# Sliding-window two-layer convolution with residual, then batch-normalised self-attention, sixteen images

A Trainium2 kernel in raw Bass, and a series of changes to it. Each change is traced through the code, then its result is given.

For each of 16 images, SP loads shifted channel windows of the padded input into 19 slices of `windows`, and the tensor engine runs `hidden_main` and `hidden_shared` into PSUM banks 0 to 5. An image takes eight slots, one for each of four groups and two pixel halves. In each slot the scalar engine applies relu into `hidden`, the tensor engine's `dx` multiplies by the second weights, and the vector engine's `sum_x1` adds bias and input into `x1`. The image is then split into high and low parts, projected to theta, phi and g, scored, put through a softmax, attended and added back to `x1`, which SP stores by quarters. Every engine runs its own instruction stream, and counting semaphores, most of which grow from image to image, order the reads and writes between them.

## The inputs

The reference program's inputs, by name, type and shape:

~~~text
x: float32 [16, 512, 32, 32]
L0_conv_w1: float32 [32, 64, 144]
L0_conv_b1: float32 [2048]
L0_conv_w2: float32 [32, 16, 64]
L0_conv_b2: float32 [512]
L1_conv_theta_w: float32 [128, 512]
L1_conv_theta_b: float32 [128]
L1_conv_phi_w: float32 [128, 512]
L1_conv_phi_b: float32 [128]
L1_conv_g_w: float32 [128, 512]
L1_conv_g_b: float32 [128]
L1_conv_w_w: float32 [512, 128]
L1_conv_w_b: float32 [512]
L1_conv_bn_gamma: float32 [512]
L1_conv_bn_beta: float32 [512]
L1_conv_bn_mean: float32 [512]
L1_conv_bn_var: float32 [512]
~~~

## The kernel

This version passes the check below.

~~~python
import concourse.bass as bass
from concourse import mybir
from contextlib import ExitStack
F32 = mybir.dt.float32
F32R = mybir.dt.float32r
ALU = mybir.AluOpType
ACT = mybir.ActivationFunctionType
AX = mybir.AxisListType
P = 128
BATCH, CHANNELS, SIDE = 16, 512, 32
PIXELS = SIDE * SIDE
PITCH = SIDE + 1
PADDED = PITCH * (SIDE + 2) + 2
BLOCKS = CHANNELS // P
HALF = PIXELS // 2
HALF_ROWS = SIDE // 2
HIDDEN, MODEL_CH, WINDOW = 64, 16, 144
MODELS = 32
PAIRS = MODELS // 2
GROUPS = BLOCKS
GROUP_PAIRS = PAIRS // GROUPS
SLOTS = 2 * GROUPS
SHIFTS = [(0, 0)] + [(r, c) for r in (-1, 0, 1) for c in (-1, 0, 1) if (r, c) != (0, 0)]
QBLOCKS = PIXELS // P
QUARTER = 2 * P
QUARTERS = PIXELS // QUARTER
ROWS_HELD = 4
BN_EPS = 1e-5
UNIT = 32
UNITS = CHANNELS // UNIT
PAIR_UNITS = 2 * WINDOW // UNIT
FIRST, SECOND = 0, 1
INSIDE_ONE = UNITS - P // UNIT
def offset(shift):
    dr, dc = SHIFTS[shift]
    return dr * PITCH + dc
def first_unit(p, which):
    return PAIR_UNITS * p + (0 if which == FIRST else 5)
def shared_unit(p):
    return PAIR_UNITS * p + 4
CROSSING = sorted(first_unit(p, which) for p in range(PAIRS) for which in (FIRST, SECOND)
                  if first_unit(p, which) % UNITS > INSIDE_ONE)
WINDOWS = INSIDE_ONE + 1 + len(CROSSING)
def window_of(unit):
    r = unit % UNITS
    return r if r <= INSIDE_ONE else INSIDE_ONE + 1 + CROSSING.index(unit)
def plain_of(unit):
    return unit % UNITS // 4 * 4
def window_dmas(w):
    return 1 if w <= INSIDE_ONE else 2
FIRST_READ = {}
LAST_GROUP = {}
for _g in range(GROUPS):
    for _q in range(GROUP_PAIRS):
        for _which in (FIRST, SECOND):
            _w = window_of(first_unit(GROUP_PAIRS * _g + _q, _which))
            FIRST_READ.setdefault(_w, (_g, "main", _q))
            LAST_GROUP[_w] = _g
    for _q in range(GROUP_PAIRS):
        _w = plain_of(shared_unit(GROUP_PAIRS * _g + _q))
        FIRST_READ.setdefault(_w, (_g, "shared", _q))
        LAST_GROUP[_w] = _g
for _g in range(GROUPS):
    LAST_GROUP[4 * _g] = max(LAST_GROUP[4 * _g], _g)
READ_ORDER = list(FIRST_READ)
def conv_attention(nc, x, w_mains, w_shareds, w2_pairs, proj_t, ww, per_channel, out):
    with ExitStack() as ctx:
        def sb(name, shape, dt=F32):
            return ctx.enter_context(nc.sbuf_tensor(name, shape, dt))
        def sem(name):
            return ctx.enter_context(nc.semaphore(name))
        windows = sb("windows", [P, WINDOWS, PADDED])
        x1 = sb("x1", [P, BLOCKS, PIXELS])
        x1_hi = sb("x1_hi", [P, BLOCKS, PIXELS], F32R)
        x1_lo = sb("x1_lo", [P, BLOCKS, PIXELS], F32R)
        hidden = sb("hidden", [P, GROUP_PAIRS, HALF])
        w_main = sb("w_main", [P, PAIRS, 2, HIDDEN])
        w_shared = sb("w_shared", [P, GROUPS, 2 * HIDDEN])
        w2s = sb("w2s", [P, PAIRS, 2 * MODEL_CH])
        wp_hi = sb("wp_hi", [P, 3, BLOCKS, P], F32R)
        wp_lo = sb("wp_lo", [P, 3, BLOCKS, P], F32R)
        ww_hi = sb("ww_hi", [P, CHANNELS], F32R)
        ww_lo = sb("ww_lo", [P, CHANNELS], F32R)
        arena = sb("arena", [P, 6 * PIXELS], F32R)
        probs = sb("probs", [P, 2, PIXELS])
        y_hi = sb("y_hi", [P, QUARTER], F32R)
        y_lo = sb("y_lo", [P, QUARTER], F32R)
        ident = sb("ident", [P, P])
        columns = sb("columns", [P, per_channel.shape[1]])
        b1s, b2s, pbs = columns[:, 0:16], columns[:, 16:20], columns[:, 20:23]
        bn = columns[:, 23:43].rearrange("p (v k) -> p v k", v=5)
        inv = sb("inv", [P, BLOCKS])
        shift = sb("shift", [P, BLOCKS])
        bn_a = sb("bn_a", [P, BLOCKS])
        bn_b = sb("bn_b", [P, BLOCKS])
        neg_max = sb("neg_max", [P, 2])
        row_sum = sb("row_sum", [P, ROWS_HELD])
        row_inv = sb("row_inv", [P, ROWS_HELD])
        def in_arena(at, blocks, cols):
            return arena[:, at * PIXELS:at * PIXELS + blocks * cols].rearrange("p (b c) -> p b c", b=blocks)
        tp_hi, tp_lo = in_arena(0, 2, PIXELS), in_arena(2, 2, PIXELS)
        g_hi, g_lo = in_arena(4, QBLOCKS, P), in_arena(5, QBLOCKS, P)
        pt_hi, pt_lo = (x1_lo[:, 2 * e:2 * e + 2, :].rearrange("p k n -> p (k n)").rearrange(
            "p (b c) -> p b c", b=QBLOCKS) for e in range(2))
        hidden_halves = hidden[:, :, :].rearrange("p q n -> p (q n)").rearrange("p (s n) -> p s n", s=2)
        softmax_rows = [probs[:, 0, :], probs[:, 1, :], hidden_halves[:, 0, :], hidden_halves[:, 1, :]]
        g_t = hidden_halves[:, 1, :]
        probs_flat = probs[:, :, :].rearrange("p e n -> p (e n)")
        wp_raw = probs_flat[:, 0:3 * BLOCKS * P].rearrange("p (w k o) -> p w k o", w=3, k=BLOCKS)
        ww_raw = probs_flat[:, 3 * BLOCKS * P:4 * BLOCKS * P].rearrange("p (k o) -> p k o", k=BLOCKS)
        ps = ctx.enter_context(nc.psum_tensor("ps", [P, 8, HALF], F32))
        HIDDEN_BANKS, BANK_T, BANK_Y, BANK_DX = 6, 4, 6, 7
        WB, GAMMA, BETA, MEAN, VAR = range(5)
        def hidden_bank(s, q):
            return (GROUP_PAIRS * s + q) % HIDDEN_BANKS
        def y_bank(j):
            return BANK_Y + j % 2
        def z_bank(j, v):
            return y_bank(j + 1 - v)
        score_banks = [ps[:, 0:2, :], ps[:, 2:4, :]]
        def shifted(image, shift_of, half):
            at = (1 + HALF_ROWS * half) * PITCH + 1 + offset(shift_of)
            return image[:, at:at + HALF_ROWS * PITCH].rearrange("p (h w) -> p h w", w=PITCH)[:, :, 0:SIDE]
        columns_loaded = sem("columns_loaded")
        w_main_loaded = [sem(f"w_main_loaded_{g}") for g in range(GROUPS)]
        w_shared_loaded = sem("w_shared_loaded")
        w2_loaded = sem("w2_loaded")
        w_l1_loaded = sem("w_l1_loaded")
        window_loaded = [sem(f"window_loaded_{w}") for w in range(WINDOWS)]
        ident_zero = sem("ident_zero")
        ident_ready = sem("ident_ready")
        wp_rounded = sem("wp_rounded")
        wp_split = sem("wp_split")
        bn_step = sem("bn_step")
        var_ready = sem("var_ready")
        std_ready = sem("std_ready")
        ww_scaled = sem("ww_scaled")
        ww_transposed = sem("ww_transposed")
        ww_rounded = sem("ww_rounded")
        ww_split = sem("ww_split")
        hidden_summed = sem("hidden_summed")
        hidden_ready = sem("hidden_ready")
        dx_summed = sem("dx_summed")
        x1_ready = sem("x1_ready")
        x1_rounded = sem("x1_rounded")
        x1_split = sem("x1_split")
        projected = sem("projected")
        proj_biased = sem("proj_biased")
        tp_split = sem("tp_split")
        scored = sem("scored")
        max_found = sem("max_found")
        exp_done = sem("exp_done")
        inv_done = sem("inv_done")
        normalized = sem("normalized")
        transposed = sem("transposed")
        t_rounded = sem("t_rounded")
        t_split = sem("t_split")
        y_summed = sem("y_summed")
        y_rounded = sem("y_rounded")
        y_split = sem("y_split")
        z_summed = sem("z_summed")
        out_added = sem("out_added")
        stored = [sem("stored_0"), sem("stored_1")]
        TH, PH, G = 0, 1, 2
        PROJECTIONS = [(0, TH, 2), (0, PH, 3), (1, PH, 6), (0, G, 4), (1, G, 5), (1, TH, 6)]
        def proj_step(half, w):
            return [p[:2] for p in PROJECTIONS].index((half, w))
        T_PER = 2 * (QBLOCKS + 1)
        SLOT_PAIRS = SLOTS * GROUP_PAIRS
        block = ctx.enter_context(nc.Block())
        @block.sync
        def _(sp):
            def load_window(n, w):
                if w <= INSIDE_ONE:
                    sp.dma_start(windows[:, w, :], x[n, w * UNIT:w * UNIT + P, :]).then_inc(window_loaded[w], 16)
                    return
                unit = CROSSING[w - INSIDE_ONE - 1]
                s, r = divmod(unit, UNITS)
                rows = (UNITS - r) * UNIT
                sp.dma_start(windows[0:rows, w, :], x[n, r * UNIT:CHANNELS, :]).then_inc(window_loaded[w], 16)
                delta = offset(s + 1) - offset(s)
                a, b = max(0, -delta), min(PADDED, PADDED - delta)
                sp.dma_start(windows[rows:P, w, a:b], x[n, 0:P - rows, a + delta:b + delta]
                             ).then_inc(window_loaded[w], 16)
            def load_freed(n, grp):
                sp.wait_ge(hidden_summed, ((n - 1) * SLOTS + 2 * grp + 2) * GROUP_PAIRS)
                for w in READ_ORDER:
                    if LAST_GROUP[w] == grp:
                        if w == 4 * grp:
                            sp.wait_ge(x1_ready, (n - 1) * SLOTS + 2 * grp + 2)
                        load_window(n, w)
            def store_quarter(n, j):
                sp.wait_ge(out_added, n * 8 + 2 * j + 2)
                sp.dma_start(out[n, :, j * QUARTER:(j + 1) * QUARTER].rearrange("(k p) n -> p k n", p=P),
                             x1[:, :, j * QUARTER:(j + 1) * QUARTER]).then_inc(stored[j // 2], 16)
            def batch(n, has_next, has_second):
                if has_next:
                    load_freed(n + 1, GROUPS - 1)
                for j in range(QUARTERS):
                    store_quarter(n, j)
                if has_second:
                    for grp in range(GROUPS - 1):
                        load_freed(n + 2, grp)
            def load_w_main(grp):
                pairs = slice(GROUP_PAIRS * grp, GROUP_PAIRS * (grp + 1))
                sp.dma_start(w_main[:, pairs, :, :], w_mains[:, pairs]).then_inc(w_main_loaded[grp], 16)
            load_w_main(0)
            for w in READ_ORDER:
                if FIRST_READ[w] == (0, "shared", 0):
                    sp.dma_start(w_shared[:, :, :], w_shareds).then_inc(w_shared_loaded, 16)
                    sp.dma_start(columns[:, :], per_channel).then_inc(columns_loaded, 16)
                if FIRST_READ[w][0] == 0:
                    load_window(0, w)
            sp.dma_start(w2s[:, :, :], w2_pairs).then_inc(w2_loaded, 16)
            for grp in range(1, GROUPS):
                load_w_main(grp)
                for w in READ_ORDER:
                    if FIRST_READ[w][0] == grp:
                        load_window(0, w)
            for w in range(3):
                sp.dma_start(wp_raw[:, w, :, :], proj_t[w].rearrange("(k p) o -> p k o", p=P)).then_inc(w_l1_loaded, 16)
            sp.dma_start(ww_raw, ww.rearrange("(k p) o -> p k o", p=P)).then_inc(w_l1_loaded, 16)
            for grp in range(GROUPS - 1):
                load_freed(1, grp)
            with sp.Fori(0, BATCH - 2) as n:
                batch(n, True, True)
            batch(BATCH - 2, True, False)
            batch(BATCH - 1, False, False)
            for s in stored:
                sp.wait_ge(s, 16 * 2 * BATCH)
        W_L1_DMAS = 4
        @block.tensor
        def _(pe):
            mm = nc.tensor.matmul
            def await_window(n, w, grp, kind, q):
                if FIRST_READ[w] == (grp, kind, q):
                    pe.wait_ge(window_loaded[w], (n + 1) * window_dmas(w) * 16)
            def await_bank(n, s, q):
                i = GROUP_PAIRS * s + q
                if i >= HIDDEN_BANKS:
                    pe.wait_ge(hidden_ready, n * SLOT_PAIRS + i - HIDDEN_BANKS + 1)
                elif not (isinstance(n, int) and n == 0):
                    if s == 0:
                        pe.wait_ge(exp_done, (n - 1) * QBLOCKS + QBLOCKS - 1 + q // 2)
                    elif q == 0:
                        pe.wait_ge(t_split, n * T_PER)
            def hidden_main(n, s, q):
                grp, half = divmod(s, 2)
                p = GROUP_PAIRS * grp + q
                await_bank(n, s, q)
                for which in (FIRST, SECOND):
                    unit = first_unit(p, which)
                    w = window_of(unit)
                    if half == 0:
                        await_window(n, w, grp, "main", q)
                    rows = slice(HIDDEN * which, HIDDEN * (which + 1))
                    mm(ps[rows, hidden_bank(s, q), :], w_main[:, p, which, :],
                       shifted(windows[:, w, :], unit // UNITS, half), start=True, stop=False, skip_group_check=True)
            def hidden_shared(n, s):
                grp, half = divmod(s, 2)
                if half == 0:
                    for q in range(GROUP_PAIRS):
                        await_window(n, plain_of(shared_unit(GROUP_PAIRS * grp + q)), grp, "shared", q)
                for q in range(GROUP_PAIRS):
                    unit = shared_unit(GROUP_PAIRS * grp + q)
                    rows = slice(UNIT * q, UNIT * (q + 1))
                    mm(ps[:, hidden_bank(s, q), :], w_shared[rows, grp, :],
                       shifted(windows[rows, plain_of(unit), :], unit // UNITS, half), start=False, stop=True,
                       skip_group_check=True).then_inc(hidden_summed, 1)
            def dx(n, s):
                pe.wait_ge(hidden_ready, n * SLOT_PAIRS + (s + 1) * GROUP_PAIRS)
                if s > 0:
                    pe.wait_ge(x1_ready, n * SLOTS + s)
                elif not (isinstance(n, int) and n == 0):
                    pe.wait_ge(out_added, n * 8)
                for q in range(GROUP_PAIRS):
                    last = mm(ps[32 * q:32 * q + 32, BANK_DX, :], w2s[:, s // 2 * GROUP_PAIRS + q, :],
                              hidden[:, q, :], start=True, stop=True)
                last.then_inc(dx_summed, 1)
            def project(n, half, w, blocks):
                step = proj_step(half, w)
                bank = ps[:, PROJECTIONS[step][2], :]
                cols = slice(half * HALF, (half + 1) * HALF)
                for k in blocks:
                    mm(bank, wp_hi[:, w, k, :], x1_hi[:, k, cols], start=(k == 0), stop=False)
                    mm(bank, wp_hi[:, w, k, :], x1_lo[:, k, cols], start=False, stop=False)
                    last = mm(bank, wp_lo[:, w, k, :], x1_hi[:, k, cols], start=False, stop=(k == BLOCKS - 1))
                if blocks[-1] == BLOCKS - 1:
                    last.then_inc(projected, 1)
            def scores(n, i):
                if i == 0:
                    pe.wait_ge(tp_split, n * 4 + 3)
                if i == QBLOCKS // 2:
                    pe.wait_ge(tp_split, n * 4 + 4)
                if i >= 2:
                    pe.wait_ge(exp_done, n * QBLOCKS + i - 1)
                rows = slice(i * P, (i + 1) * P)
                for half in range(2):
                    bank, cols = ps[:, 2 * (i % 2) + half, :], slice(half * HALF, (half + 1) * HALF)
                    mm(bank, tp_hi[:, TH, rows], tp_hi[:, PH, cols], start=True, stop=False)
                    mm(bank, tp_hi[:, TH, rows], tp_lo[:, PH, cols], start=False, stop=False)
                    last = mm(bank, tp_lo[:, TH, rows], tp_hi[:, PH, cols], start=False, stop=True)
                last.then_inc(scored, 1)
            def transpose(n, tau):
                for u in range(2):
                    if tau == 0:
                        src = g_t
                        if u == 0:
                            pe.wait_ge(proj_biased, n * 6 + 5)
                    else:
                        if u == 0:
                            pe.wait_ge(normalized, n * QBLOCKS + tau)
                        pe.wait_ge(t_split, n * T_PER + 2 * (tau - 1) + u + 1)
                        src = softmax_rows[(tau - 1) % ROWS_HELD]
                    for v in range(4):
                        c = (4 * u + v) * P
                        last = nc.tensor.transpose(ps[:, BANK_T + u, v * P:(v + 1) * P], src[:, c:c + P], ident[:, :])
                    last.then_inc(transposed, 1)
            def attend(n, j):
                if j > 0:
                    pe.wait_ge(out_added, n * 8 + 2 * j - 1)
                bank = ps[:, y_bank(j), 0:QUARTER]
                for m in range(QBLOCKS):
                    if m % 4 == 0:
                        pe.wait_ge(t_split, n * T_PER + 2 * (2 * j + 2) + m // 4 + 1)
                    mm(bank, g_hi[:, m, :], pt_hi[:, m, :], start=(m == 0), stop=False)
                    mm(bank, g_hi[:, m, :], pt_lo[:, m, :], start=False, stop=False)
                    last = mm(bank, g_lo[:, m, :], pt_hi[:, m, :], start=False, stop=(m == QBLOCKS - 1))
                last.then_inc(y_summed, 1)
            def output(n, j, v):
                if v == 0:
                    pe.wait_ge(y_rounded, n * QUARTERS + j + 1)
                    if j > 0:
                        pe.wait_ge(out_added, n * 8 + 2 * j)
                places = [ps[:, z_bank(j, v), e * QUARTER:(e + 1) * QUARTER] for e in range(2)]
                for e in range(2):
                    c = slice((2 * v + e) * P, (2 * v + e + 1) * P)
                    mm(places[e], ww_hi[:, c], y_hi[:, :], start=(e == 0), stop=False, skip_group_check=True)
                    mm(places[e], ww_lo[:, c], y_hi[:, :], start=False, stop=False, skip_group_check=True)
                if v == 0:
                    pe.wait_ge(y_split, n * QUARTERS + j + 1)
                for e in range(2):
                    c = slice((2 * v + e) * P, (2 * v + e + 1) * P)
                    last = mm(places[e], ww_hi[:, c], y_lo[:, :], start=False, stop=True, skip_group_check=True)
                last.then_inc(z_summed, 1)
            def end_slot(n, s):
                dx(n, s - 1)
                hidden_shared(n, s)
            def image_slot(n, s):
                for q in range(GROUP_PAIRS):
                    hidden_main(n, s, q)
                end_slot(n, s)
            def batch(n, has_next):
                early, late = range(BLOCKS - 1), range(BLOCKS - 1, BLOCKS)
                pe.wait_ge(x1_split, n * SLOTS + 2 * (BLOCKS - 2) + 1)
                project(n, 0, TH, early)
                project(n, 0, PH, early)
                dx(n, SLOTS - 1)
                pe.wait_ge(x1_split, n * SLOTS + SLOTS - 1)
                project(n, 0, TH, late)
                project(n, 0, PH, late)
                project(n, 1, PH, early)
                pe.wait_ge(x1_split, n * SLOTS + SLOTS)
                project(n, 1, PH, late)
                project(n, 0, G, range(BLOCKS))
                project(n, 1, G, range(BLOCKS))
                scores(n, 0)
                transpose(n, 0)
                scores(n, 1)
                project(n, 1, TH, range(BLOCKS))
                for i in range(QBLOCKS):
                    j = i // 2
                    if i % 2 == 0:
                        if i + 2 < QBLOCKS:
                            scores(n, i + 2)
                        elif has_next:
                            hidden_main(n + 1, 0, 0)
                            hidden_main(n + 1, 0, 1)
                        if j > 0:
                            attend(n, j - 1)
                        transpose(n, i + 1)
                    else:
                        if j > 0:
                            output(n, j - 1, 0)
                        if i + 2 < QBLOCKS:
                            scores(n, i + 2)
                        elif has_next:
                            hidden_main(n + 1, 0, 2)
                            hidden_main(n + 1, 0, 3)
                        transpose(n, i + 1)
                        if j > 0:
                            output(n, j - 1, 1)
                if has_next:
                    hidden_shared(n + 1, 0)
                attend(n, QUARTERS - 1)
                if has_next:
                    hidden_main(n + 1, 1, 0)
                    hidden_main(n + 1, 1, 1)
                output(n, QUARTERS - 1, 0)
                output(n, QUARTERS - 1, 1)
                if has_next:
                    hidden_main(n + 1, 1, 2)
                    hidden_main(n + 1, 1, 3)
                    end_slot(n + 1, 1)
                    for s in range(2, SLOTS):
                        image_slot(n + 1, s)
            pe.wait_ge(w_main_loaded[0], 16)
            for q in range(GROUP_PAIRS):
                hidden_main(0, 0, q)
            pe.wait_ge(w_shared_loaded, 16)
            hidden_shared(0, 0)
            pe.wait_ge(w2_loaded, 16)
            for s in range(1, SLOTS):
                if s % 2 == 0:
                    pe.wait_ge(w_main_loaded[s // 2], 16)
                image_slot(0, s)
            pe.wait_ge(ident_ready, 1)
            pe.wait_ge(ww_scaled, BLOCKS)
            for k in range(BLOCKS):
                last = nc.tensor.transpose(ps[:, BANK_Y, k * P:(k + 1) * P], ww_raw[:, k, :], ident[:, :])
            last.then_inc(ww_transposed, 1)
            pe.wait_ge(wp_split, 1)
            pe.wait_ge(ww_split, 1)
            with pe.Fori(0, BATCH - 1) as n:
                batch(n, True)
            batch(BATCH - 1, False)
        @block.scalar
        def _(act):
            activation = nc.scalar.activation
            def relu(n, s, q):
                act.wait_ge(hidden_summed, (n * SLOTS + s) * GROUP_PAIRS + q + 1)
                column = s // 2 * GROUP_PAIRS + q
                activation(hidden[:, q, :], ps[:, hidden_bank(s, q), :], ACT.Relu,
                           bias=b1s[:, column:column + 1]).then_inc(hidden_ready, 1)
            def round_x1(n, s):
                grp, half = divmod(s, 2)
                act.wait_ge(x1_ready, n * SLOTS + s + 1)
                cols = slice(half * HALF, (half + 1) * HALF)
                nc.scalar.copy(x1_hi[:, grp, cols], x1[:, grp, cols]).then_inc(x1_rounded, 1)
            def bias_projection(n, half, w):
                step = proj_step(half, w)
                act.wait_ge(projected, n * 6 + step + 1)
                cols = slice(half * HALF, (half + 1) * HALF)
                dst = g_t[:, cols] if w == G else tp_hi[:, w, cols]
                activation(dst, ps[:, PROJECTIONS[step][2], :], ACT.Identity,
                           bias=pbs[:, w:w + 1]).then_inc(proj_biased, 1)
            def exp_rows(n, i):
                act.wait_ge(max_found, n * QBLOCKS + i + 1)
                if i >= ROWS_HELD:
                    act.wait_ge(transposed, n * T_PER + 2 * (i - ROWS_HELD) + 4)
                e = slice(i % ROWS_HELD, i % ROWS_HELD + 1)
                activation(softmax_rows[i % ROWS_HELD], score_banks[i % 2], ACT.Exp,
                           bias=neg_max[:, i % 2:i % 2 + 1], accum_out=row_sum[:, e]).then_inc(exp_done, 1)
            def round_transposed(n, tau):
                for u in range(2):
                    act.wait_ge(transposed, n * T_PER + 2 * tau + u + 1)
                    src = ps[:, BANK_T + u, :].rearrange("p (m n) -> p m n", m=4)
                    if tau == 0:
                        dst = g_hi[:, 4 * u:4 * u + 4, :]
                    else:
                        if u == 0 and tau >= 3 and tau % 2 == 1:
                            act.wait_ge(y_summed, n * QUARTERS + (tau - 1) // 2)
                        c = (tau - 1) % 2 * P
                        dst = pt_hi[:, 4 * u:4 * u + 4, c:c + P]
                    nc.scalar.copy(dst, src).then_inc(t_rounded, 1)
            def round_y(n, j):
                act.wait_ge(y_summed, n * QUARTERS + j + 1)
                if j > 0:
                    act.wait_ge(z_summed, n * 8 + 2 * j)
                nc.scalar.copy(y_hi[:, :], ps[:, y_bank(j), 0:QUARTER]).then_inc(y_rounded, 1)
            def image_slot(n, s):
                for q in range(GROUP_PAIRS):
                    relu(n, s, q)
                round_x1(n, s - 1)
            def batch(n, has_next):
                bias_projection(n, 0, TH)
                bias_projection(n, 0, PH)
                round_x1(n, SLOTS - 1)
                bias_projection(n, 1, PH)
                bias_projection(n, 0, G)
                bias_projection(n, 1, G)
                round_transposed(n, 0)
                exp_rows(n, 0)
                exp_rows(n, 1)
                bias_projection(n, 1, TH)
                for i in range(QBLOCKS):
                    j = i // 2
                    if i % 2 == 0 and j > 0:
                        if i + 2 < QBLOCKS:
                            exp_rows(n, i + 2)
                        round_y(n, j - 1)
                        round_transposed(n, i + 1)
                    else:
                        round_transposed(n, i + 1)
                        if i + 2 < QBLOCKS:
                            exp_rows(n, i + 2)
                if has_next:
                    for q in range(GROUP_PAIRS):
                        relu(n + 1, 0, q)
                round_y(n, QUARTERS - 1)
                if has_next:
                    for s in range(1, SLOTS):
                        image_slot(n + 1, s)
            act.wait_ge(var_ready, 1)
            nc.scalar.sqrt(bn_b[:, :], bn_a[:, :]).then_inc(std_ready, 1)
            nc.scalar.preload_act_table(ACT.Exp)
            for q in range(GROUP_PAIRS):
                relu(0, 0, q)
            for s in range(1, SLOTS):
                image_slot(0, s)
            act.wait_ge(w_l1_loaded, 16 * W_L1_DMAS)
            nc.scalar.copy(wp_hi[:, :, :, :], wp_raw).then_inc(wp_rounded, 1)
            act.wait_ge(ww_transposed, 1)
            nc.scalar.copy(ww_hi[:, :], ps[:, BANK_Y, :]).then_inc(ww_rounded, 1)
            with act.Fori(0, BATCH - 1) as n:
                batch(n, True)
            batch(BATCH - 1, False)
        @block.vector
        def _(dve):
            stt = nc.vector.scalar_tensor_tensor
            def sum_x1(n, s):
                grp, half = divmod(s, 2)
                dve.wait_ge(dx_summed, n * SLOTS + s + 1)
                stt(out=x1[:, grp, half * HALF:(half + 1) * HALF].rearrange("p (h w) -> p h w", w=SIDE),
                    in0=ps[:, BANK_DX, :].rearrange("p (h w) -> p h w", w=SIDE), scalar=b2s[:, grp:grp + 1],
                    in1=shifted(windows[:, 4 * grp, :], 0, half), op0=ALU.add, op1=ALU.add).then_inc(x1_ready, 1)
            def split_x1(n, s):
                grp, half = divmod(s, 2)
                cols = slice(half * HALF, (half + 1) * HALF)
                dve.wait_ge(x1_rounded, n * SLOTS + s + 1)
                nc.vector.tensor_tensor(x1_lo[:, grp, cols], x1[:, grp, cols], x1_hi[:, grp, cols].bitcast(F32),
                                        ALU.subtract).then_inc(x1_split, 1)
            def split_projection(n, half, w):
                step = proj_step(half, w)
                dve.wait_ge(proj_biased, n * 6 + step + 1)
                cols = slice(half * HALF, (half + 1) * HALF)
                stt(out=tp_lo[:, w, cols], in0=ps[:, PROJECTIONS[step][2], :], scalar=pbs[:, w:w + 1],
                    in1=tp_hi[:, w, cols].bitcast(F32), op0=ALU.add, op1=ALU.subtract).then_inc(tp_split, 1)
            def find_max(n, i):
                dve.wait_ge(scored, n * QBLOCKS + i + 1)
                nc.vector.tensor_reduce(neg_max[:, i % 2:i % 2 + 1], score_banks[i % 2], op=ALU.max, axis=AX.XY,
                                        negate=True).then_inc(max_found, 1)
            def invert_sum(n, i):
                e = slice(i % ROWS_HELD, i % ROWS_HELD + 1)
                dve.wait_ge(exp_done, n * QBLOCKS + i + 1)
                nc.vector.reciprocal(row_inv[:, e], row_sum[:, e]).then_inc(inv_done, 1)
            def split_transposed(n, tau):
                for u in range(2):
                    dve.wait_ge(t_rounded, n * T_PER + 2 * tau + u + 1)
                    src = ps[:, BANK_T + u, :].rearrange("p (m n) -> p m n", m=4)
                    if tau == 0:
                        hi, lo = (t[:, 4 * u:4 * u + 4, :] for t in (g_hi, g_lo))
                    else:
                        c = (tau - 1) % 2 * P
                        hi, lo = (t[:, 4 * u:4 * u + 4, c:c + P] for t in (pt_hi, pt_lo))
                    nc.vector.tensor_tensor(lo, src, hi.bitcast(F32), ALU.subtract).then_inc(t_split, 1)
            def split_y(n, j):
                dve.wait_ge(y_rounded, n * QUARTERS + j + 1)
                nc.vector.tensor_tensor(y_lo[:, :], ps[:, y_bank(j), 0:QUARTER], y_hi[:, :].bitcast(F32),
                                        ALU.subtract).then_inc(y_split, 1)
            def add_out(n, j, v):
                dve.wait_ge(z_summed, n * 8 + 2 * j + v + 1)
                for e in range(2):
                    k = 2 * v + e
                    place = x1[:, k, j * QUARTER:(j + 1) * QUARTER]
                    last = stt(out=place, in0=ps[:, z_bank(j, v), e * QUARTER:(e + 1) * QUARTER],
                               scalar=shift[:, k:k + 1], in1=place, op0=ALU.add, op1=ALU.add)
                last.then_inc(out_added, 1)
            def batch(n, has_next):
                split_projection(n, 0, TH)
                split_projection(n, 0, PH)
                sum_x1(n, SLOTS - 1)
                split_x1(n, SLOTS - 1)
                split_projection(n, 1, PH)
                find_max(n, 0)
                split_transposed(n, 0)
                invert_sum(n, 0)
                find_max(n, 1)
                invert_sum(n, 1)
                split_projection(n, 1, TH)
                find_max(n, 2)
                split_transposed(n, 1)
                for i in range(1, QBLOCKS):
                    j = i // 2
                    if i + 1 < QBLOCKS:
                        invert_sum(n, i + 1)
                    if i % 2 == 1 and j > 0:
                        add_out(n, j - 1, 0)
                    if i + 2 < QBLOCKS:
                        find_max(n, i + 2)
                    if i % 2 == 0 and j > 0:
                        split_y(n, j - 1)
                    split_transposed(n, i + 1)
                    if i % 2 == 1 and j > 0:
                        add_out(n, j - 1, 1)
                split_y(n, QUARTERS - 1)
                add_out(n, QUARTERS - 1, 0)
                add_out(n, QUARTERS - 1, 1)
                if has_next:
                    dve.wait_ge(stored[0], (n + 1) * 32)
                    sum_x1(n + 1, 0)
                    split_x1(n + 1, 0)
                    dve.wait_ge(stored[1], (n + 1) * 32)
                    for s in range(1, SLOTS - 1):
                        sum_x1(n + 1, s)
                        split_x1(n + 1, s)
            steps = [0]
            def chain(instruction):
                steps[0] += 1
                instruction.then_inc(bn_step, 1)
                dve.wait_ge(bn_step, steps[0])
            tt, ts = nc.vector.tensor_tensor, nc.vector.tensor_scalar
            dve.wait_ge(columns_loaded, 16)
            ts(bn_a[:, :], bn[:, VAR, :], BN_EPS, None, ALU.add).then_inc(var_ready, 1)
            dve.wait_ge(std_ready, 1)
            chain(nc.vector.reciprocal(inv[:, :], bn_b[:, :]))
            chain(tt(bn_b[:, :], inv[:, :], inv[:, :], ALU.mult))
            chain(tt(bn_b[:, :], bn_b[:, :], bn_a[:, :], ALU.mult))
            chain(ts(bn_b[:, :], bn_b[:, :], -0.5, 1.5, ALU.mult, ALU.add))
            chain(tt(inv[:, :], inv[:, :], bn_b[:, :], ALU.mult))
            chain(tt(inv[:, :], inv[:, :], bn[:, GAMMA, :], ALU.mult))
            chain(tt(shift[:, :], bn[:, WB, :], bn[:, MEAN, :], ALU.subtract))
            chain(tt(shift[:, :], shift[:, :], inv[:, :], ALU.mult))
            chain(tt(shift[:, :], shift[:, :], bn[:, BETA, :], ALU.add))
            for s in range(SLOTS - 1):
                sum_x1(0, s)
                split_x1(0, s)
            dve.wait_ge(w_l1_loaded, 16 * W_L1_DMAS)
            for k in range(BLOCKS):
                ts(ww_raw[:, k, :], ww_raw[:, k, :], inv[:, k:k + 1], None, ALU.mult).then_inc(ww_scaled, 1)
            dve.wait_ge(wp_rounded, 1)
            tt(wp_lo[:, :, :, :], wp_raw, wp_hi[:, :, :, :].bitcast(F32), ALU.subtract).then_inc(wp_split, 1)
            dve.wait_ge(ww_rounded, 1)
            tt(ww_lo[:, :], ps[:, BANK_Y, :], ww_hi[:, :].bitcast(F32), ALU.subtract).then_inc(ww_split, 1)
            with dve.Fori(0, BATCH - 1) as n:
                batch(n, True)
            batch(BATCH - 1, False)
        @block.gpsimd
        def _(pool):
            def normalize(n, i):
                pool.wait_ge(inv_done, n * QBLOCKS + i + 1)
                rows, e = softmax_rows[i % ROWS_HELD], slice(i % ROWS_HELD, i % ROWS_HELD + 1)
                nc.gpsimd.tensor_tensor(rows, rows, row_inv[:, e].to_broadcast([P, PIXELS]),
                                        ALU.mult).then_inc(normalized, 1)
            def batch(n):
                for i in range(QBLOCKS):
                    normalize(n, i)
            nc.gpsimd.memset(ident[:, :], 0.0).then_inc(ident_zero, 1)
            pool.wait_ge(ident_zero, 1)
            nc.gpsimd.affine_select(out=ident[:, :], in_=ident[:, :], compare_op=ALU.not_equal, fill=1.0, base=0,
                                    pattern=[[-1, P]], channel_multiplier=1).then_inc(ident_ready, 1)
            with pool.Fori(0, BATCH) as n:
                batch(n)
def kernel(x, L0_conv_w1, L0_conv_b1, L0_conv_w2, L0_conv_b2, L1_conv_theta_w, L1_conv_theta_b, L1_conv_phi_w,
           L1_conv_phi_b, L1_conv_g_w, L1_conv_g_b, L1_conv_w_w, L1_conv_w_b, L1_conv_bn_gamma, L1_conv_bn_beta,
           L1_conv_bn_mean, L1_conv_bn_var):
    import numpy as np
    import concourse.bacc as bacc
    from concourse.bass_utils import run_bass_kernel_spmd
    x = np.asarray(x)
    padded = np.zeros((BATCH, CHANNELS, PADDED), x.dtype)
    padded[:, :, :PITCH * (SIDE + 2)].reshape(BATCH, CHANNELS, SIDE + 2, PITCH)[:, :, 1:1 + SIDE, 1:] = x
    w1 = np.asarray(L0_conv_w1).transpose(0, 2, 1)
    w_mains = np.zeros((P, PAIRS, 2, HIDDEN), w1.dtype)
    w_shareds = np.zeros((P, GROUPS, 2 * HIDDEN), w1.dtype)
    for p in range(PAIRS):
        grp, q = divmod(p, GROUP_PAIRS)
        w_mains[:, p, FIRST] = w1[2 * p, :P]
        w_mains[:, p, SECOND] = w1[2 * p + 1, WINDOW - P:]
        w_shareds[UNIT * q:UNIT * q + UNIT // 2, grp, :HIDDEN] = w1[2 * p, P:]
        w_shareds[UNIT * q + UNIT // 2:UNIT * (q + 1), grp, HIDDEN:] = w1[2 * p + 1, :WINDOW - P]
    w2 = np.asarray(L0_conv_w2).transpose(0, 2, 1).reshape(MODELS // 2, 2, HIDDEN, MODEL_CH)
    w2_pairs = np.zeros((2, HIDDEN, MODELS // 2, 2, MODEL_CH), w2.dtype)
    for model in range(2):
        w2_pairs[model, :, :, model] = w2[:, model].transpose(1, 0, 2)
    arrays = {
        "x": padded,
        "w_mains": w_mains,
        "w_shareds": w_shareds,
        "w2_pairs": w2_pairs.reshape(P, MODELS // 2, 2 * MODEL_CH),
        "proj_t": np.stack([np.asarray(w).T for w in (L1_conv_theta_w, L1_conv_phi_w, L1_conv_g_w)]),
        "ww": np.asarray(L1_conv_w_w),
        "per_channel": np.concatenate([np.asarray(v).reshape(-1, P) for v in (
            L0_conv_b1, L0_conv_b2, L1_conv_theta_b, L1_conv_phi_b, L1_conv_g_b, L1_conv_w_b, L1_conv_bn_gamma,
            L1_conv_bn_beta, L1_conv_bn_mean, L1_conv_bn_var)]).T,
    }
    arrays = {name: np.ascontiguousarray(a) for name, a in arrays.items()}
    nc = bacc.Bacc("TRN2", target_bir_lowering=False, num_devices=1)
    aps = {name: nc.dram_tensor(f"in_{name}", a.shape, mybir.dt.from_np(a.dtype), kind="ExternalInput").ap()
           for name, a in arrays.items()}
    out = nc.dram_tensor("out", (BATCH, CHANNELS, PIXELS), F32, kind="ExternalOutput").ap()
    conv_attention(nc, out=out, **aps)
    r = run_bass_kernel_spmd(nc, [{f"in_{name}": a for name, a in arrays.items()}], core_ids=[0])
    return r.results[0]["out"].reshape(x.shape)
~~~

## The check

Each version is built for the chip and then run in the instruction-level simulator with its race detector on. The run must end, and the outputs must be finite and agree with the reference within bounds. A version can fail by a data race (a PSUM bank conflict among them), a semaphore race, a deadlock, NaN or inf, wrong values, a read of memory that it has not written, or a refusal by the build. The simulator fills memory that was never written with NaN and refuses most reads of bytes that still belong to an earlier tile.

## Change 1, to the kernel above

~~~diff
--- before.py
+++ after.py
@@ -183,11 +183,15 @@
                 sp.dma_start(windows[rows:P, w, a:b], x[n, 0:P - rows, a + delta:b + delta]
                              ).then_inc(window_loaded[w], 16)
             def load_freed(n, grp):
-                sp.wait_ge(hidden_summed, ((n - 1) * SLOTS + 2 * grp + 2) * GROUP_PAIRS)
-                for w in READ_ORDER:
-                    if LAST_GROUP[w] == grp:
-                        if w == 4 * grp:
-                            sp.wait_ge(x1_ready, (n - 1) * SLOTS + 2 * grp + 2)
+                sp.wait_ge(hidden_summed, ((n - 1) * SLOTS + GROUPS + grp + 1) * GROUP_PAIRS)
+                freed = [w for w in READ_ORDER if LAST_GROUP[w] == grp]
+                added = [w for w in freed if w in (4, 8, 12)]
+                for w in freed:
+                    if w not in added:
+                        load_window(n, w)
+                if added:
+                    sp.wait_ge(x1_ready, (n - 1) * SLOTS + GROUPS + max(added) // 4 + 1)
+                    for w in added:
                         load_window(n, w)
             def store_quarter(n, j):
                 sp.wait_ge(out_added, n * 8 + 2 * j + 2)
~~~

The change makes load_freed wait for later counts of hidden_summed with groups 0 to 2 and for x1_ready before windows 4, 8 and 12, and loads these three after the other freed windows. Two things are to be checked: whether each new hidden_summed count comes after every matmul that reads the windows being freed, and whether sum_x1 has finished with each window it reads, window 0 included, before load_window refills it.

`grp, half = divmod(s, 2)` gives group grp the slots 2*grp and 2*grp+1, and `hidden_shared` adds 4 to hidden_summed per slot, after that slot's `hidden_main`. The Trainium skill (TensorE: Matmul & The Clock Gate) states that matmuls complete in program order, so the new count closes slots 0 to grp+4. The last matmul on a window freed with grp is in slot 2*grp+1: 1, 3, 5, 7 against 4, 5, 6, 7. Each count covers its readers.

`sum_x1` reads window 4*grp in the same two slots. LAST_GROUP frees window 4 with group 2, and 0, 8 and 12 with group 3. Window 4 waits for x1_ready at 4+1+1 = 6, past slots 2 and 3; windows 8 and 12 wait for 4+3+1 = 8, every slot. Window 0 has no x1_ready wait, but slot 7's `hidden_shared` follows `dx(n, 6)`, which waits for x1_ready at 6, past slots 0 and 1.

The later counts need windows of one image back and stores of two images back, which SP issues earlier, so no circle forms.

Verdict: it passes the check.

Result: the version passed the check.

## Change 2, on top of change 1

~~~diff
--- before.py
+++ after.py
@@ -249,7 +249,7 @@
                     elif q == 0:
                         pe.wait_ge(t_split, n * T_PER)
             def hidden_main(n, s, q):
-                grp, half = divmod(s, 2)
+                half, grp = divmod(s, GROUPS)
                 p = GROUP_PAIRS * grp + q
                 await_bank(n, s, q)
                 for which in (FIRST, SECOND):
@@ -261,7 +261,7 @@
                     mm(ps[rows, hidden_bank(s, q), :], w_main[:, p, which, :],
                        shifted(windows[:, w, :], unit // UNITS, half), start=True, stop=False, skip_group_check=True)
             def hidden_shared(n, s):
-                grp, half = divmod(s, 2)
+                half, grp = divmod(s, GROUPS)
                 if half == 0:
                     for q in range(GROUP_PAIRS):
                         await_window(n, plain_of(shared_unit(GROUP_PAIRS * grp + q)), grp, "shared", q)
@@ -278,7 +278,7 @@
                 elif not (isinstance(n, int) and n == 0):
                     pe.wait_ge(out_added, n * 8)
                 for q in range(GROUP_PAIRS):
-                    last = mm(ps[32 * q:32 * q + 32, BANK_DX, :], w2s[:, s // 2 * GROUP_PAIRS + q, :],
+                    last = mm(ps[32 * q:32 * q + 32, BANK_DX, :], w2s[:, s % GROUPS * GROUP_PAIRS + q, :],
                               hidden[:, q, :], start=True, stop=True)
                 last.then_inc(dx_summed, 1)
             def project(n, half, w, blocks):
@@ -356,13 +356,11 @@
                 end_slot(n, s)
             def batch(n, has_next):
                 early, late = range(BLOCKS - 1), range(BLOCKS - 1, BLOCKS)
-                pe.wait_ge(x1_split, n * SLOTS + 2 * (BLOCKS - 2) + 1)
-                project(n, 0, TH, early)
-                project(n, 0, PH, early)
+                pe.wait_ge(x1_split, n * SLOTS + GROUPS)
+                project(n, 0, TH, range(BLOCKS))
+                project(n, 0, PH, range(BLOCKS))
                 dx(n, SLOTS - 1)
                 pe.wait_ge(x1_split, n * SLOTS + SLOTS - 1)
-                project(n, 0, TH, late)
-                project(n, 0, PH, late)
                 project(n, 1, PH, early)
                 pe.wait_ge(x1_split, n * SLOTS + SLOTS)
                 project(n, 1, PH, late)
@@ -415,8 +413,8 @@
             hidden_shared(0, 0)
             pe.wait_ge(w2_loaded, 16)
             for s in range(1, SLOTS):
-                if s % 2 == 0:
-                    pe.wait_ge(w_main_loaded[s // 2], 16)
+                if s < GROUPS:
+                    pe.wait_ge(w_main_loaded[s], 16)
                 image_slot(0, s)
             pe.wait_ge(ident_ready, 1)
             pe.wait_ge(ww_scaled, BLOCKS)
@@ -433,11 +431,11 @@
             activation = nc.scalar.activation
             def relu(n, s, q):
                 act.wait_ge(hidden_summed, (n * SLOTS + s) * GROUP_PAIRS + q + 1)
-                column = s // 2 * GROUP_PAIRS + q
+                column = s % GROUPS * GROUP_PAIRS + q
                 activation(hidden[:, q, :], ps[:, hidden_bank(s, q), :], ACT.Relu,
                            bias=b1s[:, column:column + 1]).then_inc(hidden_ready, 1)
             def round_x1(n, s):
-                grp, half = divmod(s, 2)
+                half, grp = divmod(s, GROUPS)
                 act.wait_ge(x1_ready, n * SLOTS + s + 1)
                 cols = slice(half * HALF, (half + 1) * HALF)
                 nc.scalar.copy(x1_hi[:, grp, cols], x1[:, grp, cols]).then_inc(x1_rounded, 1)
@@ -523,13 +521,13 @@
         def _(dve):
             stt = nc.vector.scalar_tensor_tensor
             def sum_x1(n, s):
-                grp, half = divmod(s, 2)
+                half, grp = divmod(s, GROUPS)
                 dve.wait_ge(dx_summed, n * SLOTS + s + 1)
                 stt(out=x1[:, grp, half * HALF:(half + 1) * HALF].rearrange("p (h w) -> p h w", w=SIDE),
                     in0=ps[:, BANK_DX, :].rearrange("p (h w) -> p h w", w=SIDE), scalar=b2s[:, grp:grp + 1],
                     in1=shifted(windows[:, 4 * grp, :], 0, half), op0=ALU.add, op1=ALU.add).then_inc(x1_ready, 1)
             def split_x1(n, s):
-                grp, half = divmod(s, 2)
+                half, grp = divmod(s, GROUPS)
                 cols = slice(half * HALF, (half + 1) * HALF)
                 dve.wait_ge(x1_rounded, n * SLOTS + s + 1)
                 nc.vector.tensor_tensor(x1_lo[:, grp, cols], x1[:, grp, cols], x1_hi[:, grp, cols].bitcast(F32),
@@ -602,10 +600,11 @@
                 add_out(n, QUARTERS - 1, 1)
                 if has_next:
                     dve.wait_ge(stored[0], (n + 1) * 32)
-                    sum_x1(n + 1, 0)
-                    split_x1(n + 1, 0)
+                    for s in range(GROUPS):
+                        sum_x1(n + 1, s)
+                        split_x1(n + 1, s)
                     dve.wait_ge(stored[1], (n + 1) * 32)
-                    for s in range(1, SLOTS - 1):
+                    for s in range(GROUPS, SLOTS - 1):
                         sum_x1(n + 1, s)
                         split_x1(n + 1, s)
             steps = [0]
~~~

The change reorders the slots so that all groups of the first half precede the second, and projects the first half's TH and PH whole before the last dx. Two things are to be checked: whether x1_split at GROUPS covers everything those two projections read from x1_hi and x1_lo, and whether load_freed refills each window only after its last reader, matmul or sum_x1, in the new order.

Slots 0 to 3 are now half 0 of groups 0 to 3, and slots 4 to 7 are half 1. `project(n, 0, TH, range(BLOCKS))` and its PH twin read blocks 0 to 3, columns 0 to 511, of x1_hi and x1_lo. `split_x1` waits for x1_rounded at n*8+s+1 before it raises x1_split, so n*8+4 means four half-0 blocks rounded and split. Banks 2 and 3 were last read by relu of slot 6, and `dx(n, 6)` has waited for hidden_ready at n*32+28.

The last matmul on a window freed with grp is in slot 4+grp, the slot load_freed's count closes; the Trainium skill has matmuls complete in program order. `sum_x1` last reads windows 4, 8 and 12 in slots 5, 6 and 7, and x1_ready is awaited to 6 for window 4 and to 8 for the others. Window 0 is last read in slot 4; `dx(n, 6)`, ahead of slot 7's `hidden_shared`, waits for x1_ready at 6.

relu and dx take their columns by s % GROUPS, and stored[0] precedes the half-0 writes of x1, stored[1] the half-1 writes.

Verdict: it passes the check.

Result: the version passed the check.

## Change 3, to the kernel above

~~~diff
--- before.py
+++ after.py
@@ -519,7 +519,7 @@
         def _(dve):
             stt = nc.vector.scalar_tensor_tensor
             def sum_x1(n, s):
-                grp, half = divmod(s, 2)
+                half, grp = divmod(s, GROUPS)
                 dve.wait_ge(dx_summed, n * SLOTS + s + 1)
                 stt(out=x1[:, grp, half * HALF:(half + 1) * HALF].rearrange("p (h w) -> p h w", w=SIDE),
                     in0=ps[:, BANK_DX, :].rearrange("p (h w) -> p h w", w=SIDE), scalar=b2s[:, grp:grp + 1],
~~~

The change makes sum_x1 derive half and group from divmod(s, GROUPS) instead of divmod(s, 2). Two things are to be checked: whether the group and half that sum_x1 uses for slot s are those whose result dx left in BANK_DX, and whether round_x1 and split_x1 read, after x1_ready and x1_rounded, the part of x1 that sum_x1 wrote for that slot.

`dx(n, s)` takes `w2s[:, s // 2 * GROUP_PAIRS + q, :]` and the hidden rows of its slot, so for slot 1 BANK_DX holds group 0, half 1. `sum_x1` now computes half 0, grp 1 for slot 1: it adds column 1 of b2s and window 4, and writes x1[:, 1, 0:512]. Group 0's sums land in group 1's block. That is a wrong value, compared only after the run.

`round_x1` keeps `grp, half = divmod(s, 2)`. For slot 0 both sides mean x1[:, 0, 0:512]. For slot 1 `round_x1(0, 1)` waits for x1_ready at 2, which `sum_x1(0, 1)` raises, and then copies x1[:, 0, 512:1024]. The new divmod writes that part only in slot 4.

The vector queue stands meanwhile in `split_x1(0, 1)`, which waits for x1_rounded at 2, and only this copy raises it to 2. No later `sum_x1` can come first, so just x1[:, 0, 0:512] and x1[:, 1, 0:512] have been written. The scalar engine reads x1 where nothing has written.

Verdict: it reads memory that it has not written, or goes out of bounds.

Result: the version read memory that it had not written, or went out of bounds.

~~~text
RuntimeError: Attempt to read data for sbuf tensor x1 (id: 7) accessed memory that's uninitialized
~~~

## Change 4, on top of change 2

~~~diff
--- before.py
+++ after.py
@@ -261,7 +261,7 @@
                     mm(ps[rows, hidden_bank(s, q), :], w_main[:, p, which, :],
                        shifted(windows[:, w, :], unit // UNITS, half), start=True, stop=False, skip_group_check=True)
             def hidden_shared(n, s):
-                half, grp = divmod(s, GROUPS)
+                grp, half = divmod(s, 2)
                 if half == 0:
                     for q in range(GROUP_PAIRS):
                         await_window(n, plain_of(shared_unit(GROUP_PAIRS * grp + q)), grp, "shared", q)
~~~

The change makes hidden_shared derive group and half from divmod(s, 2), while hidden_main keeps divmod(s, GROUPS). Two things are to be checked: whether hidden_shared adds to hidden_bank(s, q) the same group and half that hidden_main started there, and whether window_loaded is waited on before the first matmul, main or shared, that reads each window.

In slot 1 `hidden_main` has half 0, grp 1, and `hidden_shared` now has grp 0, half 1; both sum into hidden_bank(1, q). Slots 1 to 6 mix sums in this way, a fault of value that only the final comparison can meet.

FIRST_READ[8] is (1, "shared", 0). `hidden_shared` awaits window 8 only with grp 1 and half 0, now slot 2, after `hidden_main(n, 2, 0)`, whose pair 8 reads it. In image 0 slot 2's wait for w_main_loaded[2] covers that load: the Trainium skill (DMA: Bandwidth & Descriptors) has a DMA's semaphore writes land after every earlier write of the same engine, and both DMAs span 128 partitions, hence 16 engines.

Image 1 has no such wait. `load_freed(1, 3)` issues window 8 last, and slots 0 and 1 await windows 0, 5, 9, 13, 2, 7, 11, 4, 12, 14, 6 and 15, all issued before it. When `hidden_main(1, 2, 0)` reads window 8, window_loaded[8] has been awaited to 16, image 0's count, while the refill brings it to 32. Read and refill are unordered, a data race.

Verdict: it fails with a data race.

Result: the version failed with a data race.

~~~text
RaceCondition: Single-core race (core 0)
READ(windows) without proper synchronization with prior op WRITE(windows) that updates window_loaded_8 to 32, but this READ only waited on window_loaded_8 >= 16. The prior op is SDMA packets on HWDGE queue of SP (qSPDynamicHW) engines 0,1,2,3,4,5,6,7,8,9,10,11,12,13,14,15 (#60 on engine 0).
Prior Instruction I-171 :  SP DMACopy out=[dt.float32@windows_set+8992:[[21356, 128], [1, 1124]], R64[SP_bcreg0_lo:SP_bcreg0_hi]] in=[dt.float32@in_x_set:R[SP_tmp_169][[1124, 128], [1, 1124]], R64[SP_bcreg0_lo:SP_bcreg0_hi]] queue=qSPDynamicHW mode=Copy oob_is_err=True cce_op=AluOpType.bypass single_packet=False ant_dge_precooked=True  update:S[window_loaded_8]+=16
[cut]
~~~
